# A change to a kernel

A Trainium2 kernel in raw Bass. Each change is traced through the code before it is run; then its result is given, and at the end why.

## The inputs

From the reference program:

~~~python
kernel_name = 'mk_adaln_d1_jaxref_r4_3e8f2e'
~~~

The reference program's inputs, by name, type and shape:

~~~text
L0_attn_x: float32 [4, 512, 512]
L0_attn_Wxproj: float32 [257, 512]
L0_attn_Winproj: float32 [128, 512]
L0_attn_Woutproj: float32 [512, 128]
L0_attn_conv_w: float32 [512, 1, 4]
L0_attn_conv_b: float32 [512]
L0_attn_A_log: float32 [128]
L0_attn_D: float32 [512]
L0_ffn_w_router: float32 [2, 512]
L0_ffn_w_fc: float32 [2, 2048, 512]
L0_ffn_w_proj: float32 [2, 512, 2048]
L0_c: float32 [4, 512]
L0_wmod: float32 [512, 3072]
~~~

## The kernel

This version passes the check below. Parts that the changes do not touch are left out, as marked.

~~~python
import concourse.bass as bass
from concourse import mybir
import numpy as np
from contextlib import ExitStack
F32 = mybir.dt.float32
F32R = mybir.dt.float32r
I32 = mybir.dt.int32
U32 = mybir.dt.uint32
ALU = mybir.AluOpType
ACT = mybir.ActivationFunctionType
P = 128
NB = 4
L = 512
DM = 512
S = 128
TAPS = 4
PAD = TAPS - 1
HID = 2048
NE = 2
TOK = NB * L
KT = DM // P
TJ = L // P
UNITS = (3, 4, 4, 4, 2)
NU = len(UNITS)
FIRST = (0, 3, 7, 11, 15)
NSUB = sum(UNITS)
WIDE = max(UNITS)
ROWS = NSUB * P
HB = 256
NHB = HID // HB
HM = HB // P
CH = 8
ROW = DM + 8
XRING = 3
GRING = 8
EPS = 1e-5
NO_TOKEN = 2 * TOK - 1
class Steps:
    def __init__(self, eng, sem):
        self.eng, self.sem, self.n = eng, sem, 0
    def mark(self, ins):
        ins.then_inc(self.sem, 1)
        self.n += 1
        return self.n
    def settle(self):
        self.eng.wait_ge(self.sem, self.n)
    def link(self, ins):
        self.mark(ins)
        self.settle()
def wait(eng, sem, count):
    if isinstance(count, int) and count <= 0:
        return
    eng.wait_ge(sem, count)
def build(nc, x, cT, wmod, wx, win, wout, conv_w, conv_b, A_log, Dvec, w_router, wffn, out):
    with ExitStack() as ctx:
        base = (nc.sbuf_base + 63) // 64 * 64
        def at(name, shape, dt, offset):
            return nc.alloc_sbuf_tensor_at(name, shape, dt, offset=base + offset)
        def sem(name):
            return ctx.enter_context(nc.semaphore(name))
        def psum(name):
            return ctx.enter_context(nc.psum_tensor(name, [P, 512], F32))
        CHB = CH * 512 * 4
        o_raw, o_whi = 0, CHB
        o_wlo = o_whi + CHB + 2 * TJ * ROW * 4
        o_xs = o_wlo + 2 * CHB
        XSB = KT * ROWS * 4
        o_acc = o_xs + 2 * XSB
        AB = HM * WIDE * P * 4
        o_a = o_acc + NSUB * DM * 4
        o_const = o_a + 3 * AB
        raw = at("raw", [P, CH, 512], F32, o_raw)
# ... lines 73 to 77 left out
        acc = at("acc", [P, NSUB, DM], F32, o_acc)
        ahi = at("ahi", [P, HM, WIDE * P], F32R, o_a)
        a_full = at("a_full", [P, HM, WIDE * P], F32, o_a + AB)
        alo = at("alo", [P, HM, WIDE * P], F32R, o_a + AB)
        twice_h = at("twice_h", [P, HM, WIDE * P], F32, o_a + 2 * AB)
        gb_row = [at(f"gb_row{o}", [P, DM], F32, o_wlo + o * DM * 4) for o in range(GRING)]
        ZB = TJ * DM * 4
        res = at("res", [P, 2, TJ, ROW], F32, o_whi + CHB)
        z = [at(f"z{b}", [P, TJ, DM], F32, o) for b, o in enumerate((o_wlo + CHB, o_wlo + CHB + ZB, o_raw, o_raw + ZB))]
        bc = at("bc", [P, NB, DM], F32, o_wlo + CHB)
        z2 = at("z2", [P, TJ, DM], F32, o_wlo + CHB + ZB)
        cur = [o_xs + XSB]
        limit = [o_const]
        def take(name, shape, dt=F32):
            o = cur[0]
            cur[0] += (int(np.prod(shape[1:])) * 4 + 31) // 32 * 32
            assert cur[0] <= limit[0], (name, cur[0] - limit[0])
            return at(name, shape, dt, o)
        x_in = take("x_in", [P, XRING, TJ, DM])
# ... lines 97 to 114 left out
        const = take
        wout_sb = const("wout_sb", [P, DM])
        ident = const("ident", [P, P])
        before = const("before", [P, P])
        ones = const("ones", [P, P])
        colidx = const("colidx", [P, P])
        gap = const("gap", [P, ROW])
        wdb = const("wdb", [P, KT, P])
        c_sb = const("c_sb", [P, KT * NB])
        sc = const("sc", [P, KT * NB])
# ... lines 125 to 146 left out
        st2 = const("st2", [P, TJ, 6])
# ... lines 148 to 153 left out
        nm2 = const("nm2", [P, TJ])
# ... lines 155 to 159 left out
        den = const("den", [P, TJ])
# ... lines 161 to 167 left out
        posI = const("posI", [P, 2, TJ], I32)
        offI = const("offI", [P, 2, TJ], I32)
        tokbat = const("tokbat", [P, NB * TJ, 2], I32)
        tokF = const("tokF", [P, NB * TJ])
# ... lines 172 to 176 left out
        gapI = const("gapI", [P, 1], I32)
# ... lines 178 to 187 left out
        startf = const("startf", [P, NU])
        startI = const("startI", [P, NU], I32)
        pickI = const("pickI", [P, NU + 1], I32)
        rowI = const("rowI", [P, NSUB], I32)
        row15 = const("row15", [P, ROW])
        res_row = [at(f"res_row{n}", [P, ROW], F32, o_raw + n * ROW * 4) for n in range(2 * CHB // (ROW * 4))] + [row15, gap]
        bank = [psum(f"bank{i}") for i in range(8)]
        pT = bank[0:2]
        pB, pC, pD, pX = bank[2:6]
# ... lines 197 to 199 left out
        ga_dram = nc.dram_tensor("ga_rows", [NB, DM], F32, kind="Internal").ap()
        gb_dram = nc.dram_tensor("gb_rows", [NB, DM], F32, kind="Internal").ap()
        wd_dram = nc.dram_tensor("router_rows", [NB, DM], F32, kind="Internal").ap()
        res_dram = nc.dram_tensor("sorted_residuals", [ROWS, ROW], F32, kind="Internal").ap()
        s_c = sem("c_landed")
        s_wm = [sem(f"wmod_landed{i}") for i in range(6)]
        s_small = sem("small_landed")
# ... lines 207 to 210 left out
        s_md = sem("mod_stored")
        s_x = [sem(f"x_landed{b}") for b in range(NB)]
        s_raw = [sem("raw_fc_landed"), sem("raw_proj_landed")]
        s_rr = [sem(f"res_row_landed{n}") for n in range(NSUB)]
        s_sc2 = [sem(f"residuals_scattered{i}") for i in range(2)]
        SC2_TOTAL = (16 * (NB // 2 * TJ + 1), 16 * NB // 2 * TJ)
        s_gr = [sem(f"gb_row_landed{o}") for o in range(GRING)]
        s_out = sem("out_scattered")
        s_pass = sem("waits_passed")
        s_const = sem("pool_consts")
# ... lines 221 to 243 left out
        s_zT = sem("zT_done")
# ... lines 245 to 259 left out
        s_x2 = sem("x2_ready")
# ... lines 261 to 268 left out
        s_tw = sem("top_weight_ready")
        s_pad = sem("residual_padding_ready")
# ... lines 271 to 280 left out
        s_tid = sem("token_numbers_ready")
        s_n0 = sem("count_ready")
        s_vec = sem("unit_constants")
        s_unit = sem("units_assigned")
        s_idx = sem("unit_rows_ready")
        s_dve = sem("dve_steps")
        s_xhi = sem("sorted_hi_ready")
        s_xlo = sem("sorted_lo_ready")
        s_whi = sem("weights_hi_ready")
        s_wlo = sem("weights_lo_ready")
# ... lines 291 to 296 left out
        s_au = sem("a_used_first_half")
        s_yy = sem("y_done")
        s_yu = sem("y_used")
        s_fin = sem("final_steps")
        s_or = sem("out_row_ready")
        NBLK = NB * TJ
        FROM_BACK = ROWS - P
        out_bank = (pO[0], pO[1], pX, pB)
        ORDER = (1, 2, 3, 0)
# ... lines 306 to 310 left out
        def _(sp):
            def load_wmod(n, row):
                sp.dma_start(wm[n][:, :, :], wmod[row]).then_inc(s_wm[n], 16)
            def load_x(b):
                wait(sp, s_x2, TJ * (b - XRING + 1))
                sp.dma_start(x_in[:, b % XRING], x[b]).then_inc(s_x[b], 16)
            sp.dma_start(c_sb[:, :], cT).then_inc(s_c, 16)
            load_x(0)
            load_wmod(0, 1)
            load_wmod(1, 0)
            for dst, src in ((cw[:, :, :], conv_w), (cb[:, :], conv_b), (Dv[:, :], Dvec), (Al[:, :], A_log)):
                sp.dma_start(dst, src).then_inc(s_small, 16)
            sp.dma_start(wr[:, :, :], w_router).then_inc(s_wr, 16)
            for dst, src in ((wx_sb[:, :, :], wx), (win_sb[:, :, :], win), (wout_sb[:, :], wout)):
                sp.dma_start(dst, src).then_inc(s_wt, 16)
            load_wmod(2, 2)
            load_x(1)
            load_x(2)
            load_wmod(3, 4)
            load_wmod(4, 3)
            load_wmod(5, 5)
            def store_rows(dram, n):
                sp.wait_ge(s_row, n + 1)
                for k in range(KT):
                    sp.dma_start(dram[:, P * k:P * k + P], rowT[NB * k:NB * k + NB, n, :]).then_inc(s_md, 16)
            store_rows(ga_dram, 0)
            sp.wait_ge(s_md, 64)
            for b in range(NB):
                sp.dma_start(ga_bc[:, b, :], ga_dram[b].partition_broadcast(P)).then_inc(s_gbc, 16)
            store_rows(wd_dram, 1)
            sp.wait_ge(s_md, 128)
            sp.wait_ge(s_zT, KT)
            for b in range(NB):
                sp.dma_start(bc[:, b, :], wd_dram[b].partition_broadcast(P)).then_inc(s_bc, 16)
            load_x(3)
            store_rows(gb_dram, 2)
            for i in range(2):
                sp.wait_ge(s_zT, KT * (3 + i))
                sp.dma_start(raw[:, 4 * i:4 * i + 4], wffn[0][:, 4 * i:4 * i + 4]).then_inc(s_raw[i], 16)
            for i in range(2):
                sp.wait_ge(s_whi, 4 * i + 4)
                sp.wait_ge(s_wlo, 4 * i + 4)
                sp.dma_start(raw[:, 4 * i:4 * i + 4], wffn[1, :, 4 * i:4 * i + 4]).then_inc(s_raw[i], 16)
            with sp.Fori(2, NHB) as hb:
                for i in range(2):
                    sp.wait_ge(s_whi, CH * (hb - 1) + 4 * i + 4)
                    sp.wait_ge(s_wlo, CH * (hb - 1) + 4 * i + 4)
                    sp.dma_start(raw[:, 4 * i:4 * i + 4], wffn[hb, :, 4 * i:4 * i + 4]).then_inc(s_raw[i], 16)
        @block.gpsimd
        def _(pool):
            pool.memset(ident[:, :], 0.0).then_inc(s_const, 1)
            pool.memset(before[:, :], 1.0).then_inc(s_const, 1)
            pool.iota(tokbat[:, :, 0], pattern=[[P, NB * TJ]], base=0, channel_multiplier=1).then_inc(s_const, 1)
            pool.iota(tokbat[:, :, 1], pattern=[[1, NB], [0, TJ]], base=0, channel_multiplier=0).then_inc(s_const, 1)
            pool.memset(gap[:, :], 0.0).then_inc(s_const, 1)
            pool.iota(colidx[:, :].bitcast(I32), pattern=[[1, P]], base=0, channel_multiplier=0).then_inc(s_const, 1)
            pool.wait_ge(s_const, 6)
            pool.affine_select(out=ident[:, :], in_=ident[:, :], compare_op=ALU.not_equal, fill=1.0, base=0,
                               pattern=[[-1, P]], channel_multiplier=1).then_inc(s_const, 1)
            pool.affine_select(out=before[:, :], in_=before[:, :], compare_op=ALU.is_gt, fill=0.0, base=0,
                               pattern=[[1, P]], channel_multiplier=-1).then_inc(s_const, 1)
            pool.iota(gap[:, DM + 1:DM + 2].bitcast(I32), pattern=[[0, 1]], base=NO_TOKEN,
                      channel_multiplier=0).then_inc(s_const, 1)
            pool.memset(res[:, :, :, DM:ROW], 0.0).then_inc(s_pad, 1)
            for u in range(NU):
                left = NSUB - FIRST[u] - UNITS[u]
                pool.memset(width[:, u:u + 1], float(UNITS[u])).then_inc(s_vec, 1)
                pool.memset(reach[:, u:u + 1], float(UNITS[u] + left)).then_inc(s_vec, 1)
                pool.memset(behind[:, u:u + 1], float(P * left)).then_inc(s_vec, 1)
            pool.wait_ge(s_const, 9)
            pool.wait_ge(s_pad, 1)
            def low(hb, c):
                pool.wait_ge(s_whi, CH * hb + c + 1)
                pool.tensor_tensor(Wlo[:, hb % 2, c, :], raw[:, c, :], Whi[:, hb % 2, c, :].bitcast(F32),
                                   ALU.subtract).then_inc(s_wlo, 1)
            for b in range(NB):
                wait(pool, s_sc2[b % 2], 16 * TJ * (b // 2))
                pool.tensor_copy(res[:, b % 2, :, DM + 1:DM + 3].bitcast(I32), tokbat[:, TJ * b:TJ * b + TJ, :]).then_inc(s_tid, 1)
                pool.wait_ge(s_pos, b + 1)
                pool.wait_ge(s_tw, b + 1)
                pool.wait_ge(s_tid, b + 1)
                for j in range(TJ):
                    pool.indirect_dma_start(out=res_dram, out_offset=bass.IndirectOffsetOnAxis(ap=posI[:, b % 2, j:j + 1], axis=0),
                                            in_=res[:, b % 2, j, :], in_offset=None).then_inc(s_sc2[b % 2], 16)
            pool.wait_ge(s_n0, 1)
            pool.indirect_dma_start(out=res_dram, out_offset=bass.IndirectOffsetOnAxis(ap=gapI[:, 0:1], axis=0),
                                    in_=gap[:, :], in_offset=None).then_inc(s_sc2[0], 16)
            with pool.Fori(1, NHB) as hb:
                with pool.Fori(0, CH) as c:
                    low(hb, c)
            def gather_residual(n):
                pool.indirect_dma_start(out=res_row[n][:, :], out_offset=None, in_=res_dram,
                                        in_offset=bass.IndirectOffsetOnAxis(ap=rowI[:, n:n + 1], axis=0)).then_inc(s_rr[n], 16)
            def gather_gb(n):
                pool.wait_ge(s_rr[n], 16)
                wait(pool, s_or, n - GRING + 1)
                pool.indirect_dma_start(out=gb_row[n % GRING][:, :], out_offset=None, in_=gb_dram,
                                        in_offset=bass.IndirectOffsetOnAxis(
                                            ap=res_row[n][:, DM + 2:DM + 3].bitcast(I32), axis=0)).then_inc(s_gr[n % GRING], 16)
            pool.wait_ge(s_md, 192)
            pool.wait_ge(s_idx, NU)
            for i in range(2):
                pool.wait_ge(s_sc2[i], SC2_TOTAL[i])
            pool.wait_ge(s_whi, CH * NHB)
            pool.wait_ge(s_wlo, CH * NHB)
            for n in range(CHB // (ROW * 4)):
                gather_residual(n)
            for n in range(NSUB - 2, NSUB):
                gather_residual(n)
            pool.wait_ge(s_yy, NSUB * (NHB - 1))
            for n in range(CHB // (ROW * 4), NSUB - 2):
                gather_residual(n)
            for n in range(GRING):
                gather_gb(n)
            for n in range(NSUB):
                pool.wait_ge(s_or, n + 1)
                pool.indirect_dma_start(out=out, out_offset=bass.IndirectOffsetOnAxis(
                                            ap=res_row[n][:, DM + 1:DM + 2].bitcast(I32), axis=0),
                                        in_=acc[:, n, :], in_offset=None, bounds_check=TOK - 1,
                                        oob_is_err=False).then_inc(s_out, 16)
                if n + GRING < NSUB:
                    gather_gb(n + GRING)
            pool.wait_ge(s_out, 16 * NSUB)
        @block.scalar
        def _(act):
            def guess1(b):
                act.wait_ge(s_zz, b + 1)
                act.activation(lnv[:, :], ve[:, :], ACT.Ln).then_inc(s_l0, 1)
                act.wait_ge(s_l0, b + 1)
                act.activation(r0[:, :], lnv[:, :], ACT.Exp, scale=-0.5).then_inc(s_r0, 1)
            def normalize1(b):
                act.wait_ge(s_rs, b + 1)
                if b >= 2:
                    act.wait_ge(s_mm, b - 1)
                for j in range(TJ):
                    act.activation(z[b][:, j, :], x_in[:, b % XRING, j, :], ACT.Identity, bias=nm[:, j:j + 1],
                                   scale=rs[:, j:j + 1]).then_inc(s_z, 1)
            def modulate1(b):
                wait(act, s_cv, KT * (b - 1))
                wait(act, s_pb, 2 * (b - 1))
                for k in range(KT):
                    act.wait_ge(s_zT, KT * b + k + 1)
                    act.activation(hT[b % 2][:, k, PAD:PAD + L], pT[k % 2][:, :], ACT.Identity,
                                   bias=cols[:, 0, k, b:b + 1], scale=cols[:, 1, k, b:b + 1]).then_inc(s_hT, 1)
            def last_tap(b):
                wait(act, s_y, TJ * (b - 1))
                for k in range(KT):
                    act.wait_ge(s_hT, KT * b + k + 1)
                    act.activation(xc[:, b % 2, k, :], hT[b % 2][:, k, PAD:PAD + L], ACT.Identity,
                                   bias=cb[:, k:k + 1], scale=cw[:, k, PAD:TAPS]).then_inc(s_y0, 1)
            def exp_minus_abs(b):
                act.wait_ge(s_pd, b + 1)
                wait(act, s_hm, b)
                wait(act, s_q, TJ * (b - 1))
                act.activation(eabs[:, :], pD[:, :], ACT.Abs).then_inc(s_ab, 1)
                act.wait_ge(s_ab, b + 1)
                act.activation(eabs[:, :], eabs[:, :], ACT.Exp, scale=-1.0).then_inc(s_u, 1)
            def log_part(b):
                act.wait_ge(s_w1, 2 * b + 2)
                act.activation(lw[:, :], w1[:, :], ACT.Ln).then_inc(s_lw, 1)
            def decay(b):
                act.wait_ge(s_dl, b + 1)
                act.activation(dA[:, :], delta[:, :], ACT.Exp, scale=Acol[:, 0:1]).then_inc(s_dA, 1)
            def guess2(b):
                act.wait_ge(s_ve2, b + 1)
                act.activation(lnv2[:, :], ve2[:, :], ACT.Ln).then_inc(s_l2, 1)
                act.wait_ge(s_l2, b + 1)
                act.activation(r02[:, :], lnv2[:, :], ACT.Exp, scale=-0.5).then_inc(s_r2, 1)
            def normalize2(b):
                act.wait_ge(s_rs2, b + 1)
                if b == 0:
                    act.wait_ge(s_zT, KT * 2)
                wait(act, s_pz, TJ * b)
                for j in range(TJ):
                    act.activation(z2[:, j, :], res[:, b % 2, j, 0:DM], ACT.Identity, bias=nm2[:, j:j + 1],
                                   scale=rs2[:, j:j + 1]).then_inc(s_z2, 1)
            def margin_exp(b):
                act.wait_ge(s_al, b + 1)
                act.activation(eal[:, :], al[:, :], ACT.Exp, scale=-1.0).then_inc(s_ea, 1)
            def diagonals(b):
                wait(act, s_y, TJ * (b - 1))
                for k in range(KT):
                    act.activation(diag[:, b % 2, k, :], ident[:, :], ACT.Identity, scale=Dga[:, k, b:b + 1]).then_inc(s_diag, 1)
            def split(hb, c):
                act.activation(Whi[:, hb % 2, c, :], raw[:, c, :], ACT.Copy).then_inc(s_whi, 1)
            def place(b):
                act.wait_ge(s_off, b + 1)
# ... lines 498 to 567 left out
            def high_rows(u):
                for k in range(KT):
                    act.activation(XShi[:, k, bass.ds(start_row[u], P * UNITS[u])], XSfull[:, k, bass.ds(start_row[u], P * UNITS[u])],
                                   ACT.Copy).then_inc(s_xhi, 1)
            def job(par, hb, u, between=()):
                i, w = NU * hb + u, P * UNITS[u]
                for m in range(HM):
                    act.wait_ge(s_h[m], i + 1)
                    wait(act, s_af[m], i)
                    act.activation(twice_h[:, m, 0:w], hP[(par + u) % 2][m][:, 0:w], ACT.Relu).then_inc(s_relu[m], 1)
                for n in between:
                    high_rows(n)
                for m in range(HM):
                    act.wait_ge(s_q2[m], i + 1)
                    if m < HM - 1:
                        wait(act, s_au, i)
                    else:
                        wait(act, s_yy, NSUB * hb + FIRST[u])
                    act.activation(ahi[:, m, 0:w], twice_h[:, m, 0:w], ACT.Square, scale=0.5).then_inc(s_ah[m], 1)
                    act.activation(a_full[:, m, 0:w], twice_h[:, m, 0:w], ACT.Square, scale=0.5).then_inc(s_af[m], 1)
            def split_two(par, hb, u):
                act.wait_ge(s_raw[(u - 1) // 2], 16 * (hb + 1))
                for c in (2 * u - 2, 2 * u - 1):
                    act.activation(Whi[:, 1 - par, c, :], raw[:, c, :], ACT.Copy).then_inc(s_whi, 1)
            high_rows(0)
            high_rows(1)
            for u in range(NU):
                job(0, 0, u, (u + 2,) if u + 2 < NU else ())
                if u == 1:
                    for i in range(2):
                        act.wait_ge(s_sc2[i], SC2_TOTAL[i])
                if u > 0:
                    split_two(0, 1, u)
            def block_of_units(par, hb):
                job(par, hb, 0)
                act.wait_ge(s_yy, NSUB * hb)
                for u in range(1, NU):
                    job(par, hb, u)
                    split_two(par, hb + 1, u)
# ... lines 607 to 612 left out
        def _(pe):
            def mod_columns(r):
                pe.wait_ge(s_wm[r], 16)
                if r in (2, 3):
                    pe.wait_ge(s_cols, r if r == 3 else 1)
                for m in range(KT):
                    for k in range(KT):
                        o = KT * NB * (r + 1) + NB * m
                        mm = pe.matmul(mod_bank[r][:, o:o + NB], wm[r][:, k, P * m:P * m + P], sc[:, NB * k:NB * k + NB],
                                       start=(k == 0), stop=(k == KT - 1))
                mm.then_inc(s_mm, 1)
            def turn_columns(n, src):
                o = P * (n + 1)
                pe.transpose(turn_bank[n][0:KT * NB, o:o + P], src.rearrange("p k b -> p (k b)"), ident[:, :]).then_inc(s_tr, 1)
            def router_sums():
                pe.wait_ge(s_cols, 5)
                for n in range(2):
                    pe.wait_ge(s_wd, KT * (n + 1))
                    for k in range(KT):
                        o = KT * NB * 7 + NB * n
                        mm = pe.matmul(pO[0][:, o:o + NB], ones[:, :], wdcol[:, n, k, :], start=(k == 0), stop=(k == KT - 1))
                    mm.then_inc(s_sm, 1)
            def transposes1(b):
                for k in range(KT):
                    if k < 2:
                        wait(pe, s_e0, KT * TJ * (b - 2))
                    wait(pe, s_hT, KT * b + k - 1)
                    for j in range(TJ):
                        if k == 0:
                            pe.wait_ge(s_z, TJ * b + j + 1)
                        mm = pe.transpose(pT[k % 2][:, P * j:P * j + P], z[b][:, j, P * k:P * k + P], ident[:, :])
                    mm.then_inc(s_zT, 1)
            def delta_product(b):
                wait(pe, s_dl, b)
                for k in range(KT):
                    pe.wait_ge(s_hT, KT * b + k + 1)
                    mm = pe.matmul(pD[:, :], wdb[:, k, :], hT[b % 2][:, k, PAD:PAD + L], start=(k == 0), stop=(k == KT - 1))
                mm.then_inc(s_pd, 1)
            def C_product(b):
                wait(pe, s_hm, b)
                for k in range(KT):
                    mm = pe.matmul(pC[:, :], wx_sb[:, k, S:2 * S], hT[b % 2][:, k, PAD:PAD + L],
                                   start=(k == 0), stop=(k == KT - 1))
                mm.then_inc(s_pb, 1)
            def B_product(b):
                wait(pe, s_x2, TJ * b)
                for k in range(KT):
                    mm = pe.matmul(pB[:, :], wx_sb[:, k, 0:S], hT[b % 2][:, k, PAD:PAD + L],
                                   start=(k == 0), stop=(k == KT - 1))
                mm.then_inc(s_pb, 1)
            def state_product(b):
                for k in range(KT):
                    pe.wait_ge(s_cv, KT * b + k + 1)
                    mm = pe.matmul(pX[:, :], win_sb[:, k, :], xc[:, b % 2, k, :], start=(k == 0), stop=(k == KT - 1))
                mm.then_inc(s_px, 1)
# ... lines 668 to 684 left out
            def state_output(b, j):
                pe.matmul(out_bank[j][:, :], hs[:, P * j:P * j + P], woutg[b][:, :], start=False, stop=True).then_inc(s_y, 1)
            def prefix(b):
                pe.wait_ge(s_m1, b + 1)
                pe.wait_ge(s_x2, TJ * (b + 1))
                pe.matmul(pO[0][:, 0:TJ], before[:, :], m1[:, :], start=True, stop=True).then_inc(s_pf, 1)
                pe.matmul(pO[0][:, TJ:2 * TJ], ones[:, :], m1[:, :], start=True, stop=True).then_inc(s_pf, 1)
# ... lines 692 to 762 left out
            PARTS = ((0, 0), (0, 1), (1, 0))
            W, XS, A = (Whi, Wlo), (XShi, XSlo), (ahi, alo)
# ... lines 765 to 818 left out
            def fc_weights_ready(hb):
                pe.wait_ge(s_whi, CH * hb + CH // 2)
                pe.wait_ge(s_wlo, CH * hb + CH // 2)
            def proj_weights_ready(hb):
                pe.wait_ge(s_whi, CH * (hb + 1))
                pe.wait_ge(s_wlo, CH * (hb + 1))
# ... lines 825 to 856 left out
        def _(dve):
            own = Steps(dve, s_dve)
            def stats(rows, stt, mvt, vet, done):
                if rows is not None:
                    for j in range(TJ):
                        own.mark(dve.bn_stats(stt[:, j, :], rows(j)))
                own.settle()
                dve.sem_inc(s_pass, 1)
                for j in range(TJ):
                    own.mark(dve.bn_aggr(mvt[:, j, :], stt[:, j, :]))
                own.settle()
                dve.tensor_scalar(vet[:, :], mvt[:, :, 1], EPS, None, ALU.add).then_inc(done, 1)
            def newton(vet, guess, tmp, rst, mvt, nmt, ready):
                own.link(dve.tensor_tensor(tmp[:, :], guess[:, :], guess[:, :], ALU.mult))
                own.link(dve.tensor_tensor(tmp[:, :], tmp[:, :], vet[:, :], ALU.mult))
                own.link(dve.tensor_scalar(tmp[:, :], tmp[:, :], -0.5, 1.5, ALU.mult, ALU.add))
                own.link(dve.tensor_tensor(rst[:, :], guess[:, :], tmp[:, :], ALU.mult))
                dve.scalar_tensor_tensor(nmt[:, :], mvt[:, :, 0], -1.0, rst[:, :], ALU.mult, ALU.mult).then_inc(ready, 1)
            def stats1(b):
                dve.wait_ge(s_x[b], 16)
                wait(dve, s_rs, b)
                stats(lambda j: x_in[:, b % XRING, j, :], st, mv, ve, s_zz)
            def newton1(b):
                dve.wait_ge(s_r0, b + 1)
                dve.wait_ge(s_zz, b + 1)
                wait(dve, s_z, TJ * b)
                newton(ve, r0, tt, rs, mv, nm, s_rs)
# ... lines 884 to 895 left out
            def softplus_residue(b):
                dve.wait_ge(s_u, b + 1)
                dve.tensor_scalar(w1[:, :], eabs[:, :], 1.0, None, ALU.add).then_inc(s_w1, 1)
                dve.wait_ge(s_w1, 2 * b + 1)
                own.link(dve.scalar_tensor_tensor(eabs[:, :], w1[:, :], -1.0, eabs[:, :], ALU.add, ALU.subtract))
                dve.sem_inc(s_w1, 1)
            def softplus(b):
                dve.wait_ge(s_lw, b + 1)
                own.link(dve.tensor_tensor(lw[:, :], lw[:, :], eabs[:, :], ALU.subtract))
                dve.scalar_tensor_tensor(delta[:, :], pD[:, :], 0.0, lw[:, :], ALU.max, ALU.add).then_inc(s_dl, 1)
# ... lines 906 to 916 left out
            def residual(b, n):
                j = ORDER[n]
                dve.wait_ge(s_y, TJ * b + n + 1)
                if n == 0:
                    wait(dve, s_sc2[b % 2], 16 * TJ * (b // 2))
                dve.tensor_tensor(res[:, b % 2, j, 0:DM], out_bank[j][:, :], x_in[:, b % XRING, j, :], ALU.add).then_inc(s_x2, 1)
            def row_stats2(b, n):
                j = ORDER[n]
                dve.wait_ge(s_x2, TJ * b + n + 1)
                if n == 0:
                    wait(dve, s_rs2, b)
                own.mark(dve.bn_stats(st2[:, j, :], res[:, b % 2, j, 0:DM]))
            def stats2(b):
                stats(None, st2, mv2, ve2, s_ve2)
            def newton2(b):
                dve.wait_ge(s_r2, b + 1)
                dve.wait_ge(s_ve2, b + 1)
                wait(dve, s_z2, TJ * b)
                newton(ve2, r02, tt2, rs2, mv2, nm2, s_rs2)
            def margin_products(b):
                if b == 0:
                    dve.wait_ge(s_bc, 16 * NB)
                for j in range(TJ):
                    dve.wait_ge(s_x2, TJ * (b + 1))
                    wait(dve, s_q, TJ * b + j)
                    dve.tensor_tensor_reduce(junk[:, :], res[:, b % 2, j, 0:DM], bc[:, b, :], 1.0, 0.0, ALU.mult, ALU.add,
                                             q[:, j:j + 1]).then_inc(s_q, 1)
            def margins(b):
                dve.wait_ge(s_rs2, b + 1)
                dve.wait_ge(s_q, TJ * (b + 1))
                wait(dve, s_ea, b)
                own.mark(dve.tensor_tensor(lg[:, :], q[:, :], rs2[:, :], ALU.mult))
                own.link(dve.tensor_scalar(tt2[:, :], nm2[:, :], scal[:, 0, b:b + 1], scal[:, 1, b:b + 1], ALU.mult, ALU.add))
                own.link(dve.tensor_tensor(lg[:, :], lg[:, :], tt2[:, :], ALU.add))
                wait(dve, s_pf, 2 * b)
                dve.tensor_scalar(m1[:, :], lg[:, :], 0.0, None, ALU.is_gt).then_inc(s_m1, 1)
                dve.scalar_tensor_tensor(al[:, :], lg[:, :], -1.0, lg[:, :], ALU.mult, ALU.max).then_inc(s_al, 1)
            def candidates(b):
                dve.wait_ge(s_m1, b + 1)
                own.link(dve.tensor_tensor(pos[:, :], m1[:, :], back[:, TJ * b:TJ * b + TJ], ALU.mult))
                own.mark(dve.tensor_tensor(pos[:, :], pos[:, :], tokF[:, TJ * b:TJ * b + TJ], ALU.add))
                own.mark(dve.tensor_scalar(cand[:, :], m1[:, :], pback[:, 0:1], tokF[:, 0:1], ALU.mult, ALU.add))
# ... lines 959 to 969 left out
            def permutations(b):
                wait(dve, s_pz, TJ * b)
                for j in range(TJ):
                    dve.tensor_scalar(perm[:, j, :], colidx[:, :], place_col[:, j:j + 1], None, ALU.is_equal).then_inc(s_pm, 1)
            def positions(b):
                wait(dve, s_sc2[b % 2], 16 * TJ * (b // 2))
                dve.tensor_tensor(posI[:, b % 2, :], pos[:, :], rank[:, :], ALU.subtract).then_inc(s_pos, 1)
            def top_weight(b):
                dve.wait_ge(s_ea, b + 1)
                own.link(dve.tensor_scalar(den[:, :], eal[:, :], 1.0, None, ALU.add))
                dve.wait_ge(s_pad, 1)
                dve.reciprocal(res[:, b % 2, :, DM:DM + 1], den[:, :].rearrange("p (j o) -> p j o", o=1)).then_inc(s_tw, 1)
            def mod_columns(r, n, one):
                o = KT * NB * (r + 1)
                dve.wait_ge(s_mm, r + 1)
                return dve.tensor_scalar(cols[:, n, :, :].rearrange("p k b -> p (k b)"), mod_bank[r][:, o:o + KT * NB], one, None, ALU.add)
            def assign_units():
# ... lines 987 to 998 left out
                own.link(dve.tensor_scalar(front[:, 5:6], rest[:, 1:2], 2.0, None, ALU.is_ge))
                dve.tensor_scalar(pickI[:, :], front[:, :], -2.0, 2.0, ALU.mult, ALU.add).then_inc(s_unit, 1)
                own.mark(dve.tensor_tensor(startf[:, :], front[:, 0:NU], reach[:, :], ALU.mult))
                own.link(dve.tensor_tensor(taken[:, :], front[:, 0:NU], width[:, :], ALU.mult))
# ... lines 1003 to 1007 left out
            def clamp(n, signal):
                g = cols[:, n, :, :].rearrange("p k b -> p (k b)")
                own.mark(dve.tensor_scalar(sign[:, :], g, 0.0, 2.0, ALU.is_ge, ALU.mult))
                own.link(dve.scalar_tensor_tensor(size[:, :], g, -1.0, g, ALU.mult, ALU.max))
                own.link(dve.tensor_scalar(size[:, :], size[:, :], 0.25, None, ALU.max))
                dve.scalar_tensor_tensor(g, sign[:, :], -1.0, size[:, :], ALU.add, ALU.mult).then_inc(signal, 1)
            def turned_rows(n):
                o = P * (n + 1)
                dve.wait_ge(s_tr, n + 1)
                dve.tensor_copy(rowT[:, n, :], turn_bank[n][0:KT * NB, o:o + P]).then_inc(s_row, 1)
            def router_columns(n, src):
                for k in range(KT):
                    dve.tensor_scalar(wdcol[:, n, k, :], cols[:, src, k, :], wdiff[:, k:k + 1], None, ALU.mult).then_inc(s_wd, 1)
            def out_weights(b):
                dve.wait_ge(s_gbc, 16 * NB)
                dve.tensor_tensor(woutg[b][:, :], wout_sb[:, :], ga_bc[:, b, :], ALU.mult).then_inc(s_wg, 1)
            def lows(cs):
                for c in cs:
                    dve.wait_ge(s_whi, c + 1)
                    dve.tensor_tensor(Wlo[:, 0, c, :], raw[:, c, :], Whi[:, 0, c, :].bitcast(F32), ALU.subtract).then_inc(s_wlo, 1)
# ... lines 1028 to 1135 left out
            for j in range(TJ):
# ... lines 1137 to 1139 left out
                for k in range(KT):
                    dve.tensor_scalar(XSfull[:, k, bass.ds(first[j] + (FROM_BACK - P * n), P)], place_bank[b][j][:, P * k:P * k + P],
                                      cols[:, 3, k, b:b + 1], cols[:, 4, k, b:b + 1], ALU.mult, ALU.add).then_inc(s_e1d, 1)
            dve.tensor_scalar(gapI[:, :], tokF[:, 0:1], n0f[:, 0:1], None, ALU.add).then_inc(s_n0, 1)
            positions(b)
            top_weight(b)
            start_row = [dve.value_load(startI[0:1, u:u + 1], min_val=0, max_val=ROWS - P * UNITS[u]) for u in range(NU)]
            def low_rows(u):
                for k in range(KT):
                    dve.wait_ge(s_xhi, KT * u + k + 1)
                    dve.tensor_tensor(XSlo[:, k, bass.ds(start_row[u], P * UNITS[u])], XSfull[:, k, bass.ds(start_row[u], P * UNITS[u])],
                                      XShi[:, k, bass.ds(start_row[u], P * UNITS[u])].bitcast(F32), ALU.subtract).then_inc(s_xlo, 1)
            def unit_rows(u):
                dve.tensor_scalar(rowI[:, FIRST[u]:FIRST[u] + UNITS[u]], tokF[:, 0:UNITS[u]], startf[:, u:u + 1], None,
                                  ALU.add).then_inc(s_idx, 1)
            def twice(par, hb, u):
                i, w = NU * hb + u, P * UNITS[u]
                for m in range(HM):
                    dve.wait_ge(s_relu[m], i + 1)
                    dve.tensor_tensor(twice_h[:, m, 0:w], twice_h[:, m, 0:w], hP[(par + u) % 2][m][:, 0:w], ALU.add).then_inc(s_q2[m], 1)
            def low(hb, u):
                i, w = NU * hb + u, P * UNITS[u]
                for m in range(HM):
                    dve.wait_ge(s_af[m], i + 1)
                    dve.tensor_tensor(alo[:, m, 0:w], a_full[:, m, 0:w], ahi[:, m, 0:w].bitcast(F32),
                                      ALU.subtract).then_inc(s_al2[m], 1)
            def accumulate(mode, hb, u):
                for s in range(UNITS[u]):
                    n = FIRST[u] + s
                    dve.wait_ge(s_yy, NSUB * hb + n + 1)
                    if mode == "first":
                        dve.tensor_copy(acc[:, n, :], yP[s][:, :]).then_inc(s_yu, 1)
                    else:
                        dve.tensor_tensor(acc[:, n, :], acc[:, n, :], yP[s][:, :], ALU.add).then_inc(s_yu, 1)
            def finish_rows(u):
                rows = range(FIRST[u], FIRST[u] + UNITS[u])
                for n in rows:
                    dve.wait_ge(s_yu, NSUB * (NHB - 1) + n + 1)
                    dve.wait_ge(s_rr[n], 16)
                    dve.wait_ge(s_gr[n % GRING], 16 * (n // GRING + 1))
                    dve.scalar_tensor_tensor(acc[:, n, :], acc[:, n, :], res_row[n][:, DM:DM + 1], gb_row[n % GRING][:, :], ALU.mult,
                                             ALU.mult).then_inc(s_fin, 1)
                for n in rows:
                    dve.wait_ge(s_fin, n + 1)
                    dve.tensor_tensor(acc[:, n, :], acc[:, n, :], res_row[n][:, 0:DM], ALU.add).then_inc(s_or, 1)
            low_rows(0)
            low_rows(1)
            lows(range(4, CH))
            for u in range(NU):
# ... lines 1189 to 1191 left out
                if u > 0:
                    accumulate("first", 0, u - 1)
                low(0, u)
                unit_rows(u)
            def block_of_units(par, hb, mode="add"):
                twice(par, hb, 0)
                accumulate(mode, hb - 1, NU - 1)
                low(hb, 0)
                for u in range(1, NU):
                    twice(par, hb, u)
                    accumulate("add", hb, u - 1)
                    low(hb, u)
# ... lines 1204 to 1218 left out
def kernel(**inputs):
# ... lines 1220 to 1222 left out
    def rows(m):
        return m.reshape(m.shape[0] // P, P, -1).transpose(1, 0, 2)
# ... lines 1225 to 1242 left out
    args = [nc.dram_tensor(k, v.shape, mybir.dt.from_np(v.dtype), kind="ExternalInput").ap() for k, v in arrays.items()]
    out = nc.dram_tensor("out", (TOK, DM), F32, kind="ExternalOutput").ap()
# ... lines 1245 to 1248 left out
~~~

## The check

Each version is built for the chip and then run in the instruction-level simulator with its race detector on. The run must end, and the outputs must be finite and agree with the reference within bounds. A version can fail by a data race, a semaphore race, a deadlock, NaN or inf, wrong values, a read of memory that it has not written, or a refusal by the build. The simulator fills memory that was never written with NaN and refuses most reads of bytes that still belong to an earlier tile.

## Change 1, to the kernel above

~~~diff
--- before.py
+++ after.py
@@ -30,9 +30,8 @@
 NHB = HID // HB
 HM = HB // P
 CH = 8
-ROW = DM + 8
+META = 4
 XRING = 3
-GRING = 8
 EPS = 1e-5
 NO_TOKEN = 2 * TOK - 1
 class Steps:
@@ -62,7 +61,7 @@
             return ctx.enter_context(nc.psum_tensor(name, [P, 512], F32))
         CHB = CH * 512 * 4
         o_raw, o_whi = 0, CHB
-        o_wlo = o_whi + CHB + 2 * TJ * ROW * 4
+        o_wlo = o_whi + 2 * CHB
         o_xs = o_wlo + 2 * CHB
         XSB = KT * ROWS * 4
         o_acc = o_xs + 2 * XSB
@@ -80,9 +79,10 @@
         a_full = at("a_full", [P, HM, WIDE * P], F32, o_a + AB)
         alo = at("alo", [P, HM, WIDE * P], F32R, o_a + AB)
         twice_h = at("twice_h", [P, HM, WIDE * P], F32, o_a + 2 * AB)
-        gb_row = [at(f"gb_row{o}", [P, DM], F32, o_wlo + o * DM * 4) for o in range(GRING)]
+        EARLY = CHB // (DM * 4)
+        gb_row = [at(f"gb_row{n}", [P, DM], F32, (o_raw if n < 2 * EARLY else o_wlo - 2 * CHB) + n * DM * 4) for n in range(NSUB)]
         ZB = TJ * DM * 4
-        res = at("res", [P, 2, TJ, ROW], F32, o_whi + CHB)
+        res = at("res", [P, 2, TJ, DM], F32, o_whi + CHB)
         z = [at(f"z{b}", [P, TJ, DM], F32, o) for b, o in enumerate((o_wlo + CHB, o_wlo + CHB + ZB, o_raw, o_raw + ZB))]
         bc = at("bc", [P, NB, DM], F32, o_wlo + CHB)
         z2 = at("z2", [P, TJ, DM], F32, o_wlo + CHB + ZB)
@@ -118,7 +118,7 @@
         before = const("before", [P, P])
         ones = const("ones", [P, P])
         colidx = const("colidx", [P, P])
-        gap = const("gap", [P, ROW])
+        gap = const("gap", [P, META])
         wdb = const("wdb", [P, KT, P])
         c_sb = const("c_sb", [P, KT * NB])
         sc = const("sc", [P, KT * NB])
@@ -188,9 +188,8 @@
         startf = const("startf", [P, NU])
         startI = const("startI", [P, NU], I32)
         pickI = const("pickI", [P, NU + 1], I32)
-        rowI = const("rowI", [P, NSUB], I32)
-        row15 = const("row15", [P, ROW])
-        res_row = [at(f"res_row{n}", [P, ROW], F32, o_raw + n * ROW * 4) for n in range(2 * CHB // (ROW * 4))] + [row15, gap]
+        meta = const("meta", [P, 2, TJ, META])
+        sorted_meta = const("sorted_meta", [P, NSUB, META])
         bank = [psum(f"bank{i}") for i in range(8)]
         pT = bank[0:2]
         pB, pC, pD, pX = bank[2:6]
@@ -200,7 +199,7 @@
         ga_dram = nc.dram_tensor("ga_rows", [NB, DM], F32, kind="Internal").ap()
         gb_dram = nc.dram_tensor("gb_rows", [NB, DM], F32, kind="Internal").ap()
         wd_dram = nc.dram_tensor("router_rows", [NB, DM], F32, kind="Internal").ap()
-        res_dram = nc.dram_tensor("sorted_residuals", [ROWS, ROW], F32, kind="Internal").ap()
+        meta_dram = nc.dram_tensor("sorted_rows", [ROWS, META], F32, kind="Internal").ap()
         s_c = sem("c_landed")
         s_wm = [sem(f"wmod_landed{i}") for i in range(6)]
         s_small = sem("small_landed")
@@ -211,10 +210,11 @@
         s_md = sem("mod_stored")
         s_x = [sem(f"x_landed{b}") for b in range(NB)]
         s_raw = [sem("raw_fc_landed"), sem("raw_proj_landed")]
-        s_rr = [sem(f"res_row_landed{n}") for n in range(NSUB)]
-        s_sc2 = [sem(f"residuals_scattered{i}") for i in range(2)]
+        s_mt = sem("sorted_meta_landed")
+        s_x2o = sem("residuals_stored")
+        s_sc2 = [sem(f"meta_scattered{i}") for i in range(2)]
         SC2_TOTAL = (16 * (NB // 2 * TJ + 1), 16 * NB // 2 * TJ)
-        s_gr = [sem(f"gb_row_landed{o}") for o in range(GRING)]
+        s_gr = sem("gb_row_landed")
         s_out = sem("out_scattered")
         s_pass = sem("waits_passed")
         s_const = sem("pool_consts")
@@ -282,7 +282,6 @@
         s_n0 = sem("count_ready")
         s_vec = sem("unit_constants")
         s_unit = sem("units_assigned")
-        s_idx = sem("unit_rows_ready")
         s_dve = sem("dve_steps")
         s_xhi = sem("sorted_hi_ready")
         s_xlo = sem("sorted_lo_ready")
@@ -297,7 +296,6 @@
         s_au = sem("a_used_first_half")
         s_yy = sem("y_done")
         s_yu = sem("y_used")
-        s_fin = sem("final_steps")
         s_or = sem("out_row_ready")
         NBLK = NB * TJ
         FROM_BACK = ROWS - P
@@ -343,14 +341,33 @@
             for b in range(NB):
                 sp.dma_start(bc[:, b, :], wd_dram[b].partition_broadcast(P)).then_inc(s_bc, 16)
             load_x(3)
+            def store_residuals(b):
+                sp.wait_ge(s_x2, TJ * (b + 1))
+                sp.dma_start(out[L * b:L * b + L].rearrange("(j p) d -> p j d", p=P), res[:, b % 2]).then_inc(s_x2o, 16)
+            def load_raw(hb, i):
+                sp.dma_start(raw[:, 4 * i:4 * i + 4], wffn[hb, :, 4 * i:4 * i + 4]).then_inc(s_raw[i], 16)
+            store_residuals(0)
+            sp.wait_ge(s_zT, KT * 3)
+            load_raw(0, 0)
             store_rows(gb_dram, 2)
+            store_residuals(1)
+            sp.wait_ge(s_zT, KT * 4)
+            load_raw(0, 1)
+            store_residuals(2)
+            sp.wait_ge(s_whi, 4)
+            sp.wait_ge(s_wlo, 4)
+            load_raw(1, 0)
+            store_residuals(3)
+            sp.wait_ge(s_whi, 8)
+            sp.wait_ge(s_wlo, 8)
+            load_raw(1, 1)
+            sp.wait_ge(s_unit, 2)
+            start_row = [sp.value_load(startI[0:1, u:u + 1], min_val=0, max_val=ROWS - P * UNITS[u]) for u in range(NU)]
             for i in range(2):
-                sp.wait_ge(s_zT, KT * (3 + i))
-                sp.dma_start(raw[:, 4 * i:4 * i + 4], wffn[0][:, 4 * i:4 * i + 4]).then_inc(s_raw[i], 16)
-            for i in range(2):
-                sp.wait_ge(s_whi, 4 * i + 4)
-                sp.wait_ge(s_wlo, 4 * i + 4)
-                sp.dma_start(raw[:, 4 * i:4 * i + 4], wffn[1, :, 4 * i:4 * i + 4]).then_inc(s_raw[i], 16)
+                sp.wait_ge(s_sc2[i], SC2_TOTAL[i])
+            for u in range(NU):
+                sp.dma_start(sorted_meta[:, FIRST[u]:FIRST[u] + UNITS[u], :],
+                             meta_dram[bass.ds(start_row[u], P * UNITS[u]), :].rearrange("(s p) c -> p s c", p=P)).then_inc(s_mt, 16)
             with sp.Fori(2, NHB) as hb:
                 for i in range(2):
                     sp.wait_ge(s_whi, CH * (hb - 1) + 4 * i + 4)
@@ -369,9 +386,9 @@
                                pattern=[[-1, P]], channel_multiplier=1).then_inc(s_const, 1)
             pool.affine_select(out=before[:, :], in_=before[:, :], compare_op=ALU.is_gt, fill=0.0, base=0,
                                pattern=[[1, P]], channel_multiplier=-1).then_inc(s_const, 1)
-            pool.iota(gap[:, DM + 1:DM + 2].bitcast(I32), pattern=[[0, 1]], base=NO_TOKEN,
+            pool.iota(gap[:, 1:2].bitcast(I32), pattern=[[0, 1]], base=NO_TOKEN,
                       channel_multiplier=0).then_inc(s_const, 1)
-            pool.memset(res[:, :, :, DM:ROW], 0.0).then_inc(s_pad, 1)
+            pool.memset(meta[:, :, :, :], 0.0).then_inc(s_pad, 1)
             for u in range(NU):
                 left = NSUB - FIRST[u] - UNITS[u]
                 pool.memset(width[:, u:u + 1], float(UNITS[u])).then_inc(s_vec, 1)
@@ -385,51 +402,38 @@
                                    ALU.subtract).then_inc(s_wlo, 1)
             for b in range(NB):
                 wait(pool, s_sc2[b % 2], 16 * TJ * (b // 2))
-                pool.tensor_copy(res[:, b % 2, :, DM + 1:DM + 3].bitcast(I32), tokbat[:, TJ * b:TJ * b + TJ, :]).then_inc(s_tid, 1)
+                pool.tensor_copy(meta[:, b % 2, :, 1:3].bitcast(I32), tokbat[:, TJ * b:TJ * b + TJ, :]).then_inc(s_tid, 1)
                 pool.wait_ge(s_pos, b + 1)
                 pool.wait_ge(s_tw, b + 1)
                 pool.wait_ge(s_tid, b + 1)
                 for j in range(TJ):
-                    pool.indirect_dma_start(out=res_dram, out_offset=bass.IndirectOffsetOnAxis(ap=posI[:, b % 2, j:j + 1], axis=0),
-                                            in_=res[:, b % 2, j, :], in_offset=None).then_inc(s_sc2[b % 2], 16)
+                    pool.indirect_dma_start(out=meta_dram, out_offset=bass.IndirectOffsetOnAxis(ap=posI[:, b % 2, j:j + 1], axis=0),
+                                            in_=meta[:, b % 2, j, :], in_offset=None).then_inc(s_sc2[b % 2], 16)
             pool.wait_ge(s_n0, 1)
-            pool.indirect_dma_start(out=res_dram, out_offset=bass.IndirectOffsetOnAxis(ap=gapI[:, 0:1], axis=0),
+            pool.indirect_dma_start(out=meta_dram, out_offset=bass.IndirectOffsetOnAxis(ap=gapI[:, 0:1], axis=0),
                                     in_=gap[:, :], in_offset=None).then_inc(s_sc2[0], 16)
             with pool.Fori(1, NHB) as hb:
                 with pool.Fori(0, CH) as c:
                     low(hb, c)
-            def gather_residual(n):
-                pool.indirect_dma_start(out=res_row[n][:, :], out_offset=None, in_=res_dram,
-                                        in_offset=bass.IndirectOffsetOnAxis(ap=rowI[:, n:n + 1], axis=0)).then_inc(s_rr[n], 16)
             def gather_gb(n):
-                pool.wait_ge(s_rr[n], 16)
-                wait(pool, s_or, n - GRING + 1)
-                pool.indirect_dma_start(out=gb_row[n % GRING][:, :], out_offset=None, in_=gb_dram,
+                pool.indirect_dma_start(out=gb_row[n][:, :], out_offset=None, in_=gb_dram,
                                         in_offset=bass.IndirectOffsetOnAxis(
-                                            ap=res_row[n][:, DM + 2:DM + 3].bitcast(I32), axis=0)).then_inc(s_gr[n % GRING], 16)
+                                            ap=sorted_meta[:, n, 2:3].bitcast(I32), axis=0)).then_inc(s_gr, 16)
             pool.wait_ge(s_md, 192)
-            pool.wait_ge(s_idx, NU)
-            for i in range(2):
-                pool.wait_ge(s_sc2[i], SC2_TOTAL[i])
+            pool.wait_ge(s_mt, 16 * NU)
             pool.wait_ge(s_whi, CH * NHB)
             pool.wait_ge(s_wlo, CH * NHB)
-            for n in range(CHB // (ROW * 4)):
-                gather_residual(n)
-            for n in range(NSUB - 2, NSUB):
-                gather_residual(n)
+            for n in range(EARLY):
+                gather_gb(n)
             pool.wait_ge(s_yy, NSUB * (NHB - 1))
-            for n in range(CHB // (ROW * 4), NSUB - 2):
-                gather_residual(n)
-            for n in range(GRING):
+            for n in range(EARLY, NSUB):
                 gather_gb(n)
+            pool.wait_ge(s_x2o, 16 * NB)
             for n in range(NSUB):
                 pool.wait_ge(s_or, n + 1)
-                pool.indirect_dma_start(out=out, out_offset=bass.IndirectOffsetOnAxis(
-                                            ap=res_row[n][:, DM + 1:DM + 2].bitcast(I32), axis=0),
-                                        in_=acc[:, n, :], in_offset=None, bounds_check=TOK - 1,
-                                        oob_is_err=False).then_inc(s_out, 16)
-                if n + GRING < NSUB:
-                    gather_gb(n + GRING)
+                pool.indirect_dma_start(out=out, out_offset=bass.IndirectOffsetOnAxis(ap=sorted_meta[:, n, 1:2].bitcast(I32), axis=0),
+                                        in_=acc[:, n, :], in_offset=None, bounds_check=TOK - 1, oob_is_err=False,
+                                        compute_op=ALU.add).then_inc(s_out, 16)
             pool.wait_ge(s_out, 16 * NSUB)
         @block.scalar
         def _(act):
@@ -482,7 +486,7 @@
                     act.wait_ge(s_zT, KT * 2)
                 wait(act, s_pz, TJ * b)
                 for j in range(TJ):
-                    act.activation(z2[:, j, :], res[:, b % 2, j, 0:DM], ACT.Identity, bias=nm2[:, j:j + 1],
+                    act.activation(z2[:, j, :], res[:, b % 2, j, :], ACT.Identity, bias=nm2[:, j:j + 1],
                                    scale=rs2[:, j:j + 1]).then_inc(s_z2, 1)
             def margin_exp(b):
                 act.wait_ge(s_al, b + 1)
@@ -594,8 +598,7 @@
             for u in range(NU):
                 job(0, 0, u, (u + 2,) if u + 2 < NU else ())
                 if u == 1:
-                    for i in range(2):
-                        act.wait_ge(s_sc2[i], SC2_TOTAL[i])
+                    act.wait_ge(s_x2o, 16 * NB)
                 if u > 0:
                     split_two(0, 1, u)
             def block_of_units(par, hb):
@@ -918,14 +921,14 @@
                 j = ORDER[n]
                 dve.wait_ge(s_y, TJ * b + n + 1)
                 if n == 0:
-                    wait(dve, s_sc2[b % 2], 16 * TJ * (b // 2))
-                dve.tensor_tensor(res[:, b % 2, j, 0:DM], out_bank[j][:, :], x_in[:, b % XRING, j, :], ALU.add).then_inc(s_x2, 1)
+                    wait(dve, s_x2o, 16 * (b - 1))
+                dve.tensor_tensor(res[:, b % 2, j, :], out_bank[j][:, :], x_in[:, b % XRING, j, :], ALU.add).then_inc(s_x2, 1)
             def row_stats2(b, n):
                 j = ORDER[n]
                 dve.wait_ge(s_x2, TJ * b + n + 1)
                 if n == 0:
                     wait(dve, s_rs2, b)
-                own.mark(dve.bn_stats(st2[:, j, :], res[:, b % 2, j, 0:DM]))
+                own.mark(dve.bn_stats(st2[:, j, :], res[:, b % 2, j, :]))
             def stats2(b):
                 stats(None, st2, mv2, ve2, s_ve2)
             def newton2(b):
@@ -939,7 +942,7 @@
                 for j in range(TJ):
                     dve.wait_ge(s_x2, TJ * (b + 1))
                     wait(dve, s_q, TJ * b + j)
-                    dve.tensor_tensor_reduce(junk[:, :], res[:, b % 2, j, 0:DM], bc[:, b, :], 1.0, 0.0, ALU.mult, ALU.add,
+                    dve.tensor_tensor_reduce(junk[:, :], res[:, b % 2, j, :], bc[:, b, :], 1.0, 0.0, ALU.mult, ALU.add,
                                              q[:, j:j + 1]).then_inc(s_q, 1)
             def margins(b):
                 dve.wait_ge(s_rs2, b + 1)
@@ -978,7 +981,7 @@
                 dve.wait_ge(s_ea, b + 1)
                 own.link(dve.tensor_scalar(den[:, :], eal[:, :], 1.0, None, ALU.add))
                 dve.wait_ge(s_pad, 1)
-                dve.reciprocal(res[:, b % 2, :, DM:DM + 1], den[:, :].rearrange("p (j o) -> p j o", o=1)).then_inc(s_tw, 1)
+                dve.reciprocal(meta[:, b % 2, :, 0:1], den[:, :].rearrange("p (j o) -> p j o", o=1)).then_inc(s_tw, 1)
             def mod_columns(r, n, one):
                 o = KT * NB * (r + 1)
                 dve.wait_ge(s_mm, r + 1)
@@ -1149,9 +1152,6 @@
                     dve.wait_ge(s_xhi, KT * u + k + 1)
                     dve.tensor_tensor(XSlo[:, k, bass.ds(start_row[u], P * UNITS[u])], XSfull[:, k, bass.ds(start_row[u], P * UNITS[u])],
                                       XShi[:, k, bass.ds(start_row[u], P * UNITS[u])].bitcast(F32), ALU.subtract).then_inc(s_xlo, 1)
-            def unit_rows(u):
-                dve.tensor_scalar(rowI[:, FIRST[u]:FIRST[u] + UNITS[u]], tokF[:, 0:UNITS[u]], startf[:, u:u + 1], None,
-                                  ALU.add).then_inc(s_idx, 1)
             def twice(par, hb, u):
                 i, w = NU * hb + u, P * UNITS[u]
                 for m in range(HM):
@@ -1172,16 +1172,13 @@
                     else:
                         dve.tensor_tensor(acc[:, n, :], acc[:, n, :], yP[s][:, :], ALU.add).then_inc(s_yu, 1)
             def finish_rows(u):
-                rows = range(FIRST[u], FIRST[u] + UNITS[u])
-                for n in rows:
+                if u == 0:
+                    dve.wait_ge(s_mt, 16 * NU)
+                for n in range(FIRST[u], FIRST[u] + UNITS[u]):
                     dve.wait_ge(s_yu, NSUB * (NHB - 1) + n + 1)
-                    dve.wait_ge(s_rr[n], 16)
-                    dve.wait_ge(s_gr[n % GRING], 16 * (n // GRING + 1))
-                    dve.scalar_tensor_tensor(acc[:, n, :], acc[:, n, :], res_row[n][:, DM:DM + 1], gb_row[n % GRING][:, :], ALU.mult,
-                                             ALU.mult).then_inc(s_fin, 1)
-                for n in rows:
-                    dve.wait_ge(s_fin, n + 1)
-                    dve.tensor_tensor(acc[:, n, :], acc[:, n, :], res_row[n][:, 0:DM], ALU.add).then_inc(s_or, 1)
+                    dve.wait_ge(s_gr, 16 * (EARLY if n < EARLY else NSUB))
+                    dve.scalar_tensor_tensor(acc[:, n, :], acc[:, n, :], sorted_meta[:, n, 0:1], gb_row[n][:, :], ALU.mult,
+                                             ALU.mult).then_inc(s_or, 1)
             low_rows(0)
             low_rows(1)
             lows(range(4, CH))
@@ -1192,7 +1189,6 @@
                 if u > 0:
                     accumulate("first", 0, u - 1)
                 low(0, u)
-                unit_rows(u)
             def block_of_units(par, hb, mode="add"):
                 twice(par, hb, 0)
                 accumulate(mode, hb - 1, NU - 1)
~~~

### Trace

1. The diff, in order.
- Constants: `ROW`, `GRING` go; `META = 4` comes; `o_wlo` becomes `o_whi + 2 * CHB`.
- `gb_row`: 17 buffers over raw, Whi and Wlo; `res` rows shrink to DM; `gap` to 4 columns.
- `rowI`, `row15`, `res_row` go; `meta`, `sorted_meta` come; `res_dram` becomes `meta_dram`.
- Semaphores: `s_rr`, `s_idx`, `s_fin` go; `s_mt`, `s_x2o` come; `s_gr` becomes one semaphore.
- SP: `store_residuals` into `out`, reordered raw loads, `value_load`, five loads of `sorted_meta`.
- Pool: scatters of `meta`, gathers of gb, final scatter with `compute_op=ALU.add`.
- ACT: wait on `s_x2o` instead of `s_sc2`. DVE: `residual` waits on `s_x2o`; `finish_rows` has one product.

2. Addresses. CHB = 8·512·4 = 16384. `res` is 2·4·512·4 = 16384 bytes, exactly `o_whi + CHB` up to `o_wlo`. EARLY = 16384/2048 = 8. Rows 0–7 fill raw, rows 8–15 fill the first CHB at `o_whi`, and row 16 sits at `o_wlo - 32768 + 32768 = o_wlo`. No two rows overlap. The const growth is 4-column tiles against removed 520-column ones, so space shrinks.

3. Are the gb buffers free when gathered into? Rows 0–7 wait for `s_whi` and `s_wlo` at `CH * NHB` = 64, so every split and subtraction that reads raw has ended. Rows 8–16 wait for `s_yy` at 17·7 = 119, all products of hb 0–6. Block 7 has parity 1, and `Whi[:, hb % 2]` then means the second half. The addresses in the first half of Whi and Wlo are free.

4. Who writes `meta` before its scatter? The Pool memset is waited through `s_pad`, `tensor_copy` fills columns 1:3 with `s_tid`, and the reciprocal fills column 0 with `s_tw`. The scatter waits for all three. Reuse at b = 2 waits `s_sc2[0]` at 64, which only batch 0's four scatters can supply, since batch 2's come later on Pool. DVE's `positions(b)`, printed before `top_weight(b)` at the tail, waits on the same count. Column 3 holds the memset zero.

5. `sorted_meta`: SP waits both `SC2_TOTAL` values: 16·(2·4+1) = 144 and 128, the complete totals. 2048 token rows plus 128 gap rows are 2176 = ROWS, so all read rows have been written if the units tile them; `assign_units` is partly left out. Consumers wait `s_mt` at 80, the total of five loads. Totals admit only one reading.

6. Deadlock on SP? `store_residuals(1)` stands before `load_raw(0, 1)` and needs `s_x2` = 8. Nothing printed makes `residual(1)` need that raw half. `load_x(3)` needs `s_x2` = 4 and precedes it. The `value_load` follows waits at `s_whi` and `s_wlo` 8, which ACT and `lows(range(4, CH))` supply without `sorted_meta`. The program order of `conv` and `scan` is left out; no cycle shows.

7. `out`: SP stores rows `(j p)` at L·b, the same numbering as `tokbat` (128·index + p). The final accumulating scatter waits `s_x2o` at 64, all four stores. Each token sits in one row, and gap rows hold 4095, past `TOK - 1`, hence skipped. The Trainium skill's DMA page ties accumulation to the GpSimd queue, which is used here, and asks for unique indices; both hold.

8. Does ACT's write of `Whi[:, 1]` over `res` have all readers finished? The wait at 64 covers the stores. `normalize2` read it earlier on ACT, before `high_rows(0)`, whose `s_xhi` DVE waits for in `low_rows(0)`; that wait and DVE's last reads precede its `twice`, whose `s_q2` ACT has waited on in `job`. The bytes are safe.

9. `residual` waits `wait(dve, s_x2o, 16 * (b - 1))`. At b = 0 and 1 there is no wait. At b = 2 it is `s_x2o >= 16`, meant as "store 0 has read `res[:, 0]`". Which stores may be in flight? `store_residuals(1)` needs `s_x2 >= 8`, which DVE reaches at the end of `residual(1)`, before `residual(2)`. Between stores 0 and 1 SP has waits on `s_zT` and `s_row`, and none on `s_x2o`. So stores 0 and 1 can both be in flight, 16 increments each on the one semaphore.

10. Does queue order rescue it? The Trainium skill's DMA page says completion is not FIFO per issuing engine, that the 16 engines finish independently, and that two in-flight DMAs sharing a semaphore can fill each other's count; it asks for one semaphore per in-flight slot. Eight engines of store 0 plus eight of store 1 make 16 while store 0 still reads `res[:, 0]`. Then DVE overwrites it. The old wait used `s_sc2[b % 2]`, where the count 64 could only come from batch 0.

11. At b = 3 the wait is 32, meant as stores 0 and 1. Store 2 needs `s_x2 >= 12`, given by `residual(2)` before this wait, so its increments can stand in for store 1's. The same ambiguity returns.

12. `s_gr` likewise: `s_gr >= 128` for n < 8 is meant as the eight early gathers. The nine late ones follow on Pool after `s_yy >= 119`, with no wait on `s_gr`. DVE's own wait is `s_yu >= 120`, which does not order it before the late gathers. A late gather's 16 can replace an early one's, leaving a `gb_row` unlanded. The wait at 272 is the total and sound. Before, each ring slot had its own semaphore and the next gather into it waited `s_or`.

13. Ranking. Values would most likely be right on a typical schedule, because stores and gathers have ample time. The structural fault is that waits at 16 and 32 on `s_x2o`, and 128 on `s_gr`, can be met by different increments. The `s_x2o` one is met first, at batch 2. The dependent race on `res` is its consequence, so the likelier report is the ambiguous wait. The residual doubt is whether the detector takes same-queue DMAs as ordered. The forecast is a semaphore race.

Verdict before the run: it fails with a semaphore race (chance of passing: 27 in 100).

### Result

The version failed with a semaphore race.

~~~text
SemaphoreRace: DVE (I-7197) waits for semaphore $120 residuals_stored >= 16, which can be met by SP (I-230) (incremented it to 16) and also by SP (I-239) (incremented it to 32): on hardware the wait may pass after either.
~~~

## Trying a fix

Step 9 found it: DVE's I-7197 is the wait in `residual(2)` for `residuals_stored >= 16`; SP's I-230 is store 0, reaching 16, and I-239 store 1, reaching 32. Steps 11 and 12 name the same slip at count 32 and in `s_gr`; all are mended.

~~~diff
--- before.py
+++ after.py
@@ -212,8 +212,8 @@
         s_raw = [sem("raw_fc_landed"), sem("raw_proj_landed")]
         s_mt = sem("sorted_meta_landed")
-        s_x2o = sem("residuals_stored")
+        s_x2o = [sem(f"residuals_stored{i}") for i in range(2)]
         s_sc2 = [sem(f"meta_scattered{i}") for i in range(2)]
         SC2_TOTAL = (16 * (NB // 2 * TJ + 1), 16 * NB // 2 * TJ)
-        s_gr = sem("gb_row_landed")
+        s_gr = [sem(f"gb_row_landed{i}") for i in range(2)]
         s_out = sem("out_scattered")
         s_pass = sem("waits_passed")
@@ -344,5 +344,5 @@
             def store_residuals(b):
                 sp.wait_ge(s_x2, TJ * (b + 1))
-                sp.dma_start(out[L * b:L * b + L].rearrange("(j p) d -> p j d", p=P), res[:, b % 2]).then_inc(s_x2o, 16)
+                sp.dma_start(out[L * b:L * b + L].rearrange("(j p) d -> p j d", p=P), res[:, b % 2]).then_inc(s_x2o[b % 2], 16)
             def load_raw(hb, i):
                 sp.dma_start(raw[:, 4 * i:4 * i + 4], wffn[hb, :, 4 * i:4 * i + 4]).then_inc(s_raw[i], 16)
@@ -419,5 +419,5 @@
                 pool.indirect_dma_start(out=gb_row[n][:, :], out_offset=None, in_=gb_dram,
                                         in_offset=bass.IndirectOffsetOnAxis(
-                                            ap=sorted_meta[:, n, 2:3].bitcast(I32), axis=0)).then_inc(s_gr, 16)
+                                            ap=sorted_meta[:, n, 2:3].bitcast(I32), axis=0)).then_inc(s_gr[int(n >= EARLY)], 16)
             pool.wait_ge(s_md, 192)
             pool.wait_ge(s_mt, 16 * NU)
@@ -429,5 +429,6 @@
             for n in range(EARLY, NSUB):
                 gather_gb(n)
-            pool.wait_ge(s_x2o, 16 * NB)
+            for i in range(2):
+                pool.wait_ge(s_x2o[i], 16 * NB // 2)
             for n in range(NSUB):
                 pool.wait_ge(s_or, n + 1)
@@ -599,5 +600,6 @@
                 job(0, 0, u, (u + 2,) if u + 2 < NU else ())
                 if u == 1:
-                    act.wait_ge(s_x2o, 16 * NB)
+                    for i in range(2):
+                        act.wait_ge(s_x2o[i], 16 * NB // 2)
                 if u > 0:
                     split_two(0, 1, u)
@@ -922,5 +924,5 @@
                 dve.wait_ge(s_y, TJ * b + n + 1)
                 if n == 0:
-                    wait(dve, s_x2o, 16 * (b - 1))
+                    wait(dve, s_x2o[b % 2], 16 * (b // 2))
                 dve.tensor_tensor(res[:, b % 2, j, :], out_bank[j][:, :], x_in[:, b % XRING, j, :], ALU.add).then_inc(s_x2, 1)
             def row_stats2(b, n):
@@ -1177,5 +1179,5 @@
                 for n in range(FIRST[u], FIRST[u] + UNITS[u]):
                     dve.wait_ge(s_yu, NSUB * (NHB - 1) + n + 1)
-                    dve.wait_ge(s_gr, 16 * (EARLY if n < EARLY else NSUB))
+                    dve.wait_ge(s_gr[int(n >= EARLY)], 16 * (EARLY if n < EARLY else NSUB - EARLY))
                     dve.scalar_tensor_tensor(acc[:, n, :], acc[:, n, :], sorted_meta[:, n, 0:1], gb_row[n][:, :], ALU.mult,
                                              ALU.mult).then_inc(s_or, 1)
~~~

Batches 2 and 3 each wait for 16 on their own slot's semaphore, and the slot's next store follows that wait through `s_x2`. The final waits ask for 32 on each. The gathers split into totals of 128 and 144, so no late increment can stand in. Two semaphores are added where the change removed many, and no wait gains a cycle. The remaining risk is a second fault hidden so far, in the accumulating scatters into `out` or in left-out lines. Chance of passing: 77 in 100.

The patched version passed the check.

The message is gone and the whole check passes, so the check finds no fault in the patched version, which was not run on a chip. The patch cures both faults and keeps the change. Each store still waits for nothing new, and only the late rows wait for all nine late gathers, as before. The split of `s_gr` was not run alone, so no run proves that hunk.

## Why change 1 failed

Where a wait counts increments of DMAs, an increment that it did not count is harmless only if it is ordered after the wait, or after the increments that the wait counted. Store 1 is neither: the Trainium skill's DMA page says that completion is not FIFO per issuing engine. Before the change, `s_sc2[b % 2]` at 64 could only come from batch 0's scatters at b = 2 and from batch 1's at b = 3.

A chip can be harmed: with eight engines of each store done, DVE may overwrite `res[:, 0]` while store 0 still reads it, and wrong residuals land in `out`. Not run.

The trace in hindsight. The forecast was right. Step 9 decided it, with step 10 supplying the completion rule. The recount holds: waits of 16 and 32 on `s_x2o`, a total of 64, 128 against 272 on `s_gr`, and 17·7 = 119 for `s_yy`. The message settles step 13's doubt: the checker does not take two DMAs' increments of one semaphore as ordered merely because they share a queue. Step 12's second fault on `s_gr` was not reported in this run; the patched version does not have it, since early and late gathers have a semaphore each, waited at their totals of 128 and 144. Step 6 rested partly on left-out lines (`conv`, `scan`, and the first four lows), and step 5 on `assign_units`; the patched version's pass bears both out. Step 13's remark that values would most likely be right is a guess, not run.

To carry over. When a change moves several DMAs onto one semaphore, check each wait below the total: if a later DMA can be issued before that wait passes, and also before the increments that the wait counts have all arrived, its increments can stand in for the earlier one's, even on the same queue.
